# A change to a kernel

A Trainium2 kernel in raw Bass. Each change is traced through the code before it is run; then its result is given, and at the end why.

## The inputs

The reference program's inputs, by name, type and shape:

~~~text
x: float32 [32, 128, 128]
ctx_1024: float32 [32, 128, 128]
mask_BxSxS2_if1: int32 [32, 128, 128]
g_xattn: float32 [2]
g_ffn: float32 [2]
L0_xattn_Wg: float32 [128, 8]
L0_xattn_bg: float32 [8]
L0_xattn_W1: float32 [8, 128, 512]
L0_xattn_b1: float32 [8, 512]
L0_xattn_W2: float32 [8, 512, 128]
L0_xattn_b2: float32 [8, 128]
L0_ffn_router_w: float32 [128, 4]
L0_ffn_router_b: float32 [4]
L0_ffn_w1: float32 [4, 128, 512]
L0_ffn_w3: float32 [4, 128, 512]
L0_ffn_w2: float32 [4, 512, 128]
L1_xattn_Wq: float32 [128, 128]
L1_xattn_bq: float32 [128]
L1_xattn_Wk: float32 [128, 128]
L1_xattn_bk: float32 [128]
L1_xattn_Wv: float32 [128, 128]
L1_xattn_bv: float32 [128]
L1_xattn_Wo: float32 [128, 128]
L1_xattn_bo: float32 [128]
L1_ffn_w_gate: float32 [352, 128]
L1_ffn_w_up: float32 [352, 128]
L1_ffn_w_down: float32 [128, 352]
~~~

## The kernel

This version passes the check below. Parts that the changes do not touch are left out, as marked.

~~~python
import concourse.bass as bass
from concourse import mybir
from contextlib import ExitStack
fp32 = mybir.dt.float32
fp32r = mybir.dt.float32r
int32 = mybir.dt.int32
uint32 = mybir.dt.uint32
ALU = mybir.AluOpType
ACT = mybir.ActivationFunctionType
AX = mybir.AxisListType
P = 128
B, S, D = 32, 128, 128
TG = 4
NT = TG * S
NG = B // TG
E0, E1, F = 8, 4, 512
FC = F // P
N0, N1 = E0 * FC, E1 * FC
NC = N0 + N1
NE = E0 + E1
LAG = 3
H, DK = 16, 8
HB = 4
I1 = 352
BLK = 16
LN_EPS = 1e-5
BIG = 3.0e38
# ... lines 28 to 34 stand in the diff
def expert_order(first):
    order = []
    def down(n):
        order.append(("down", n))
# ... lines 39 to 45 stand in the diff
            order.append(("lo", n - 1))
        if n >= N0:
            if n > start:
                order.append(("swiglu", n - 1))
            if n > start + 1:
                order.append(("lo", n - 2))
# ... lines 52 to 55 left out
    for n in range(N0):
        slot(n, 0)
        if first and n % FC == 0 and n < N0 - FC:
            order.extend([("split", 2 * (n // FC + 1)), ("split", 2 * (n // FC + 1) + 1)])
        if first and n >= N0 - 6:
            order.extend([("split", 2 * E0 + 2 * (n - N0 + 6)), ("split", 2 * E0 + 2 * (n - N0 + 6) + 1)])
    order.append(("lo", N0 - 1))
    for n in range(N0 - LAG, N0):
        down(n)
    order += [("half", 0), ("back", 0), ("ln", 1), ("half", 0), ("lnx", 1), ("xnT", 1), ("logits", 1), ("half", 0)]
    for n in range(N0, NC):
        slot(n, N0)
        order += {2: [("ctxT", 0)], 4: [("logits", 0)], 7: [("ln", 0)], 8: [("lnx", 0)], 10: [("xnT", 0)]}.get(n - N0, [])
    order += [("swiglu", NC - 1), ("lo", NC - 2), ("lo", NC - 1), ("half", 0)]
    for n in range(NC - LAG, NC):
# ... lines 71 to 109 stand in the diff
    for step in expert_order(first):
        if step[0] == "half":
            if layer1:
                order += l1.pop(half, [])
            half += 1
        elif experts and (prep or step not in PREP):
# ... lines 116 to 120 left out
def numbered(order, steps):
    return {step: n for n, step in enumerate(s for s in order if s[0] in steps)}
def flamingo_kernel(nc, x, ctx, mask, g_xattn, g_ffn, Wg, bg, W1, b1, W2, b2, rw, rb, w1, w3, w2,
                    Wq, bq, Wk, bk, Wv, bv, Wo, bo, w_gate, w_up, w_down, out):
    ex = ExitStack()
    with ex:
        def sb(name, shape, dt=fp32):
            return ex.enter_context(nc.sbuf_tensor(name, shape, dt))
        def sem(name):
            return ex.enter_context(nc.semaphore(name))
        W1_hi, W1_lo = sb("W1_hi", [P, E0, F], fp32r), sb("W1_lo", [P, E0, F], fp32r)
        W2_hi, W2_lo = sb("W2_hi", [P, E0, F], fp32r), sb("W2_lo", [P, E0, F], fp32r)
        w1_hi, w1_lo = sb("w1_hi", [P, E1, F], fp32r), sb("w1_lo", [P, E1, F], fp32r)
        w3_hi, w3_lo = sb("w3_hi", [P, E1, F], fp32r), sb("w3_lo", [P, E1, F], fp32r)
        w2_hi, w2_lo = sb("w2_hi", [P, E1, F], fp32r), sb("w2_lo", [P, E1, F], fp32r)
# ... lines 136 to 142 stand in the diff
        bq_pad, bk_pad = sb("bq_pad", [P, HB]), sb("bk_pad", [P, HB])
        bv_bc, bo_bc = sb("bv_bc", [P, P]), sb("bo_bc", [P, P])
        wgT, wuT, wdT = sb("wgT", [P, I1]), sb("wuT", [P, I1]), sb("wdT", [P, 3, P])
        ident = sb("ident", [P, P])
        iota = sb("iota", [P, TG, E0])
        tg, g_raw = sb("tg", [P, 4]), sb("g_raw", [P, 4])
        minus_half = sb("minus_half", [P, TG])
        xin, x1, xmid, xatt = (sb(n, [P, TG, D]) for n in ("xin", "x1", "xmid", "xatt"))
        nat = sb("nat", [P, TG, D])
        ctxT0 = sb("ctxT0", [P, NT])
        xn_hi = [sb(f"xn_hi{i}", [P, NT], fp32r) for i in range(2)]
        xn_lo = [sb(f"xn_lo{i}", [P, NT], fp32r) for i in range(2)]
        h32 = [sb(f"h32_{i}", [P, NT]) for i in range(3)]
        h_hi = [sb(f"h_hi{i}", [P, NT], fp32r) for i in range(4)]
# ... lines 157 to 162 stand in the diff
        gates = [sb(f"gates{i}", [P, TG, 8]) for i in range(2)]
        mx, ix, ixf = sb("mx", [P, TG, 8]), sb("ix", [P, TG, 8], uint32), sb("ixf", [P, TG, 2])
        gd, gt, gw = sb("gd", [P, TG]), sb("gt", [P, TG]), sb("gw", [P, TG, 2])
        oh = sb("oh", [P, TG, 8])
        ctx1, mask_sb = sb("ctx1", [P, 2, D]), sb("mask_sb", [P, 2, S], int32)
        nx = sb("nx", [P, 2, D])
# ... lines 169 to 187 stand in the diff
        consts_made, ident_made, wsplit_hi, wsplit = sem("consts_made"), sem("ident_made"), sem("wsplit_hi"), sem("wsplit")
        setup_step, gains_made, bias_made = sem("setup_step"), sem("gains_made"), sem("bias_made")
        l1w_loaded, wquant_made, l1w_made = sem("l1w_loaded"), sem("wquant_made"), sem("l1w_made")
        x_loaded, ctx_loaded = sem("x_loaded"), sem("ctx_loaded")
        up_done, gate_done, upf_done, down_done = sem("up_done"), sem("gate_done"), sem("upf_done"), sem("down_done")
        relu_done, silu_done, swiglu_done = sem("relu_done"), sem("silu_done"), sem("swiglu_done")
        hi_done, lo_done = sem("hi_done"), sem("lo_done")
        z_full, z_emptied = sem("z_full"), sem("z_emptied")
        combine_done, acc_added = sem("combine_done"), sem("acc_added")
        stats0, ve0_made, rstd0_done, ln0_done = sem("stats0"), sem("ve0_made"), sem("rstd0_done"), sem("ln0_done")
        xnhi_done = sem("xnhi_done")
        gate_diff, gate_tanh, gates_done = sem("gate_diff"), sem("gate_tanh"), sem("gates_done")
        dve_l0, dve_prep, dve_l1, zeros_made = sem("dve_l0"), sem("dve_prep"), sem("dve_l1"), sem("zeros_made")
# ... lines 201 to 207 stand in the diff
        xatt_free = [sem(f"xatt_free{j}") for j in range(TG)]
        x_v = x.rearrange("(g j) s d -> g s j d", j=TG)
        ctx_v = ctx.rearrange("(g j) s d -> g s j d", j=TG)
        def row_bc(v, n):
            return v.rearrange("(a n) -> a n", a=1).broadcast_to([P, n])
        pieces = []
        for e in range(E0):
            pieces.append((W1[e], W1_hi[:, e, :], W1_lo[:, e, :]))
# ... lines 216 to 222 left out
        gate_nat = big[:, 1, 0:3 * P].rearrange("p (w n) -> p w n", w=3)
        up_nat = big[:, 2, 0:3 * P].rearrange("p (w n) -> p w n", w=3)
        down_nat = big[:, 3, 0:I1]
# ... lines 226 to 229 left out
        def m_round(g, k):
            return g * (N_M // 2) + (M_SETUP + k) // 2
        m_at = numbered(iteration(), M_STEPS)
# ... lines 233 to 246 left out
        def _(sp):
            def load_piece(k):
                if k >= 4:
                    sp.wait_ge(stage_free, k - 3)
                dst = big[:, k % 4, :]
                src = pieces[k][0]
                if len(src.shape) == 3:
                    dst = dst.rearrange("p (c n) -> p c n", c=FC)
                sp.dma_start(dst, src).then_inc(staged[k % 4], 16)
# ... lines 256 to 259 left out
            sp.dma_start(bg_bc[:, :], row_bc(bg, E0)).then_inc(small_loaded, 16)
            sp.dma_start(bias_rows[0:N0, :], b1.rearrange("e (c p) -> (e c) p", p=P)).then_inc(small_loaded, 16)
            sp.dma_start(bias_rows[N0:N0 + E0, :], b2).then_inc(small_loaded, 16)
# ... lines 263 to 267 left out
            sp.dma_start(bv_bc[:, :], row_bc(bv, P)).then_inc(small_loaded, 16)
# ... lines 269 to 271 left out
            def tile_loads(b, j):
                sp.dma_start(ctx1[:, j % 2, :], ctx[bass.ds(b, 1)].rearrange("a s d -> s (a d)")).then_inc(c1_loaded[j % 2], 16)
                sp.dma_start(mask_sb[:, j % 2, :], mask[bass.ds(b, 1)].rearrange("a s d -> s (a d)")).then_inc(mask_loaded[j % 2], 16)
# ... lines 275 to 311 left out
        def _(pool):
# ... lines 313 to 317 left out
            def walk(g, g1, order):
                for what, i in order:
                    if (what == "up" and i < N0) or what == "swiglu":
# ... lines 321 to 327 left out
                        nc.gpsimd.tensor_scalar(h_hi[i % 4][:, :], h32[i % 3][:, :], 1.0, 0.0, ALU.mult, ALU.add).then_inc(hi_done, 1)
                    elif what == "combine" and i not in (0, E0):
# ... lines 330 to 333 left out
                        nc.gpsimd.tensor_tensor(acc[:, :], acc[:, :], part[:, :], ALU.add).then_inc(acc_added, 1)
# ... lines 335 to 341 left out
                    elif what in ("a_ln", "f_ln"):
# ... lines 343 to 345 left out
                        nc.gpsimd.tensor_scalar_add(ve1[:, :], mv1[:, 1:2], LN_EPS).then_inc(ve1_made, 1)
                        pool.wait_ge(ve1_made, n)
                        nc.gpsimd.tensor_tensor(rstd1[:, :], ve1[:, :], minus_half[:, 0:1], ALU.pow).then_inc(rstd1_done, 1)
                    elif what == "rsum":
                        pool.wait_ge(rsum_done, g1 * H + (i + 1))
                        p = pr[i % 2].rearrange("p (h k) -> p h k", h=HB)
                        nc.gpsimd.tensor_tensor(p, p, rinv[:, i % 2, :].unsqueeze(2).broadcast_to([P, HB, S]), ALU.mult).then_inc(norm_done, 1)
            each_iteration(pool, walk, lambda: None)
        @block.scalar
        def _(act):
            def split_hi(k):
                act.wait_ge(staged[k % 4], 16 * (k // 4 + 1))
                nc.scalar.activation(pieces[k][1], big[:, k % 4, :], ACT.Copy).then_inc(wsplit_hi, 1)
            act.wait_ge(small_loaded, 16 * 10)
            nc.scalar.activation(tg[:, :], g_raw[:, :], ACT.Tanh).then_inc(gains_made, 1)
            nc.scalar.activation(rw_hi[:, :], rw_sb[:, :], ACT.Copy).then_inc(gains_made, 1)
            act.wait_ge(z_full, 1)
            nc.scalar.activation(biasT[:, :], Z[:, 0:N0 + E0], ACT.Copy).then_inc(z_emptied, 1)
            split_hi(0)
            split_hi(1)
            def layer1_weights():
                act.wait_ge(m_full, 1)
# ... lines 368 to 371 left out
                nc.scalar.activation(WoT[:, :], M[0][:, 3 * P:4 * P], ACT.Copy).then_inc(m_emptied[0], 1)
                for n, dst in ((1, wgT), (2, wuT)):
                    act.wait_ge(m_full, n + 1)
                    nc.scalar.activation(dst[:, :], M[n % 2][:, 0:I1], ACT.Copy).then_inc(m_emptied[n % 2], 1)
                act.wait_ge(m_full, 4)
                nc.scalar.activation(wdT[:, 0:2, :], M[1][:, 0:2 * P].rearrange("p (c n) -> p c n", n=P), ACT.Copy)
                nc.scalar.activation(wdT[0:I1 - 2 * P, 2, :], M[1][0:I1 - 2 * P, 2 * P:3 * P], ACT.Copy).then_inc(m_emptied[1], 1)
            def walk(g, g1, order):
                z_at = numbered(order, Z_STEPS)
                def m_use(step):
                    k = m_at[step]
                    act.wait_ge(m_full, m_number(g1, k) + 1)
                    return M[k % 2], m_emptied[k % 2]
                for what, i in order:
# ... lines 386 to 390 left out
                    elif what == "cbc":
                        act.wait_ge(z_full, nz + 1)
                        if past(g) or i >= 2:
                            act.wait_ge(combine_done, g * NE + (i - 1))
                        nc.scalar.activation(cbc[i % 2][:, :], Z[:, :], ACT.Copy).then_inc(z_emptied, 1)
                    elif what == "up" and i < N0:
# ... lines 397 to 403 stand in the diff
                        act.wait_ge(lo_done, g * NC + (i - 2))
                        nc.scalar.activation(h32[i % 3][:, :], U[2 * m % 3][:, :], ACT.Silu).then_inc(silu_done, 1)
                    elif what == "xnT":
                        act.wait_ge(z_full, nz + 1)
                        if i == 0 and (past(g) or g == 0):
                            act.wait_ge(up_done, g * N0 + N0)
                        if i == 1 and past(g):
                            act.wait_ge(upf_done, g * N1)
                        nc.scalar.activation(xn_hi[i][:, :], Z[:, :], ACT.Copy).then_inc(xnhi_done, 1)
                    elif what == "ctxT":
                        act.wait_ge(z_full, nz + 1)
                        nc.scalar.activation(ctxT0[:, :], Z[:, :], ACT.Copy).then_inc(z_emptied, 1)
                    elif what == "logits":
                        act.wait_ge(gate_diff, 2 * g + 3 if i == 0 else 2 * g + 2)
                        nc.scalar.activation(gt[:, :], gd[:, :], ACT.Tanh, scale=0.5).then_inc(gate_tanh, 1)
                    elif what == "a_cx":
                        bank, emptied = m_use(step)
                        nc.scalar.activation(cxT[i % 2][:, :], bank[:, 0:2 * P], ACT.Copy).then_inc(emptied, 1)
                    elif what in ("a_q", "a_k"):
                        bank, emptied = m_use(step)
                        dst, bias = (qT, bq_pad) if what == "a_q" else (kT, bk_pad)
                        for r in range(HB):
# ... lines 426 to 449 stand in the diff
                    elif what == "f_ht":
                        bank, emptied = m_use(step)
                        nc.scalar.activation(hqT[:, 0:2, :], bank[:, 0:2 * P].rearrange("p (c n) -> p c n", n=P), ACT.Copy)
                        nc.scalar.activation(hqT[0:I1 - 2 * P, 2, :], bank[0:I1 - 2 * P, 2 * P:3 * P], ACT.Copy).then_inc(emptied, 1)
            each_iteration(act, walk, layer1_weights)
        @block.vector
        def _(dve):
            def chain(semaphore, start):
                count = [0]
                def link(ins):
                    count[0] += 1
# ... lines 461 to 489 stand in the diff
            last_set.then_inc(consts_made, 1)
            for e in range(E0):
                nc.vector.memset(iota[:, :, e:e + 1], float(e))
            setup(nc.vector.memset(lg[1][:, :, E1:8], -BIG))
            dve.wait_ge(gains_made, 2)
            nc.vector.tensor_tensor(rw_lo[:, :], rw_sb[:, :], rw_hi[:, :].bitcast(fp32), ALU.subtract).then_inc(wsplit, 1)
            split_lo(0)
# ... lines 497 to 507 stand in the diff
                link0, n0 = chain(dve_l0, g * CHAIN0)
                linkp, np_ = chain(dve_prep, (g + 1) * CHAINP)
                link1, n1 = chain(dve_l1, g1 * CHAIN1 if g1 is not None else 0)
                def m_use(step):
                    k = m_at[step]
                    dve.wait_ge(m_full, m_number(g1, k) + 1)
                    return M[k % 2], m_emptied[k % 2], m_round(g1, k) + 1
                for what, i in order:
# ... lines 516 to 520 left out
                    elif what == "swiglu":
                        m = i - N0
                        dve.wait_ge(upf_done, g * N1 + (m + 1))
                        dve.wait_ge(silu_done, g * N1 + (m + 1))
                        nc.vector.tensor_tensor(h32[i % 3][:, :], U[(2 * m + 1) % 3][:, :], h32[i % 3][:, :], ALU.mult).then_inc(swiglu_done, 1)
                    elif what == "lo":
                        dve.wait_ge(hi_done, g * NC + (i + 1))
                        nc.vector.tensor_tensor(h_lo[i % 4][:, :], h32[i % 3][:, :], h_hi[i % 4][:, :].bitcast(fp32), ALU.subtract).then_inc(lo_done, 1)
                    elif what == "combine":
                        dve.wait_ge(down_done, g * NC + FC * (i + 1))
                        dve.wait_ge(z_emptied, z_number(g, z_at["cbc", i]) + 1)
                        if i in (0, E0):
                            dst = acc
                        else:
                            dst = part
# ... lines 536 to 538 left out
                        if i < E0:
                            ins = nc.vector.scalar_tensor_tensor(dst[:, :], Y[i % 2][:, :], biasT[:, N0 + i:N0 + i + 1], cbc[i % 2][:, :], ALU.add, ALU.mult)
                        else:
                            ins = nc.vector.tensor_tensor(dst[:, :], Y[i % 2][:, :], cbc[i % 2][:, :], ALU.mult)
                        ins.then_inc(combine_done, 1)
                    elif what == "back":
                        dve.wait_ge(z_full, nz + 1)
                        src, dst, c = (xin, x1, 0) if i == 0 else (x1, xmid, 2)
                        nc.vector.scalar_tensor_tensor(dst[:, :, :], Z[:, :].rearrange("p (j d) -> p j d", j=TG), tg[:, c:c + 1], src[:, :, :],
                                                       ALU.mult, ALU.add).then_inc(z_emptied, 1)
                        dve.wait_ge(z_emptied, nz + 1)
                    elif what == "ln":
                        src, link = (xin, linkp) if i == 0 else (x1, link0)
# ... lines 552 to 560 left out
                    elif what == "lnx":
                        src = xin if i == 0 else x1
# ... lines 563 to 568 left out
                    elif what == "xnT":
                        dve.wait_ge(xnhi_done, 2 * g + 3 if i == 0 else 2 * g + 2)
                        nc.vector.tensor_tensor(xn_lo[i][:, :], Z[:, :], xn_hi[i][:, :].bitcast(fp32), ALU.subtract).then_inc(z_emptied, 1)
                    elif what == "logits":
                        link, E, bias = (linkp, E0, bg_bc) if i == 0 else (link0, E1, rb_bc)
                        n = 2 * g + 3 if i == 0 else 2 * g + 2
                        dve.wait_ge(z_full, nz + 1)
                        nc.vector.tensor_tensor(lg[i][:, :, 0:E], Z[:, 0:TG * E].rearrange("p (j e) -> p j e", j=TG),
                                                bias[:, :].unsqueeze(1).broadcast_to([P, TG, E]), ALU.add).then_inc(z_emptied, 1)
# ... lines 578 to 585 left out
                        nc.vector.tensor_tensor(gd[:, :], mx[:, :, 0], mx[:, :, 1], ALU.subtract).then_inc(gate_diff, 1)
# ... lines 587 to 591 left out
                        for w, dst in ((0, gates[i]), (1, oh)):
                            link(nc.vector.tensor_tensor(dst[:, :, :], iota[:, :, :], ixf[:, :, w:w + 1].broadcast_to([P, TG, 8]), ALU.is_equal))
                            link(nc.vector.tensor_tensor(dst[:, :, :], dst[:, :, :], gw[:, :, w:w + 1].broadcast_to([P, TG, 8]), ALU.mult))
                        nc.vector.tensor_tensor(gates[i][:, :, :], gates[i][:, :, :], oh[:, :, :], ALU.add).then_inc(gates_done, 1)
                        dve.wait_ge(gates_done, n)
                    elif what in ("a_ln", "f_ln"):
                        src = xmid if what == "a_ln" else xatt
                        link1(nc.vector.bn_stats(bn1[:, :], src[:, i, :]))
                        dve.sem_inc(dve_passed, 1)
                        nc.vector.bn_aggr(mv1[:, :], bn1[:, :]).then_inc(stats1, 1)
                    elif what == "a_lnx":
                        dve.wait_ge(rstd1_done, g1 * 2 * TG + (i + 1))
                        nc.vector.tensor_scalar(nx[:, i % 2, :], xmid[:, i, :], mv1[:, 0:1], rstd1[:, 0:1], ALU.subtract, ALU.mult).then_inc(ln1_done, 1)
                    elif what == "cap":
                        dve.wait_ge(mask_loaded[i % 2], g1 * 32 + 16 * (i // 2 + 1))
                        nc.vector.tensor_scalar(cap_t[:, :], mask_sb[:, i % 2, :], 0, BIG, ALU.not_equal, ALU.mult).then_inc(cap_made, 1)
                        dve.wait_ge(cap_made, g1 * TG + (i + 1))
# ... lines 609 to 615 stand in the diff
                        nc.vector.scalar_tensor_tensor(p, bank[:, :].rearrange("p (h k) -> p h k", h=HB), DK ** -0.5,
                                                       cap[:, :].unsqueeze(1).broadcast_to([P, HB, S]), ALU.mult, ALU.min).then_inc(emptied, 1)
                        dve.wait_ge(emptied, n)
                        nc.vector.tensor_reduce(nmax[:, i % 2, :], p, AX.X, ALU.max, negate=True).then_inc(nmax_done, 1)
                    elif what == "rsum":
                        dve.wait_ge(exp_done, g1 * H + (i + 1))
                        nc.vector.reciprocal(rinv[:, i % 2, :], rsum[:, i % 2, :]).then_inc(rsum_done, 1)
                    elif what == "wo":
                        bank, emptied, n = m_use(step)
                        nc.vector.tensor_tensor(o_t[:, :], bank[:, 0:P], bo_bc[:, :], ALU.add).then_inc(emptied, 1)
                        dve.wait_ge(emptied, n)
# ... lines 627 to 644 stand in the diff
                assert n0[0] in (0, CHAIN0) and np_[0] in (0, CHAINP) and n1[0] in (0, CHAIN1), (n0[0], np_[0], n1[0])
            each_iteration(dve, walk, layer1_weights)
        @block.tensor
        def _(pe):
            def product(dst, w_hi, w_lo, x_hi, x_lo, start=True, stop=True):
                nc.tensor.matmul(dst, w_hi, x_hi, start=start, stop=False)
                nc.tensor.matmul(dst, w_hi, x_lo, start=False, stop=False)
                return nc.tensor.matmul(dst, w_lo, x_hi, start=False, stop=stop)
            pe.wait_ge(ident_made, 1)
            pe.wait_ge(small_loaded, 16 * 10)
            nc.tensor.transpose(Z[:, 0:N0 + E0], bias_rows[:, :], ident[0:N0 + E0, 0:N0 + E0]).then_inc(z_full, 1)
            def layer1_weights():
                pe.wait_ge(l1w_loaded, 16 * 17)
                for w in range(4):
                    ins = nc.tensor.transpose(M[0][:, w * P:(w + 1) * P], attw_nat[:, w, :], ident[:, :])
                ins.then_inc(m_full, 1)
                for n, src in ((1, gate_nat), (2, up_nat)):
                    pe.wait_ge(wquant_made, n)
                    if n == 2:
                        pe.wait_ge(m_emptied[0], 1)
                    for w in range(3):
                        rows = min(P, I1 - w * P)
                        ins = nc.tensor.transpose(M[n % 2][:, w * P:w * P + rows], src[0:rows, w, :], ident[0:rows, 0:rows])
                    ins.then_inc(m_full, 1)
                pe.wait_ge(wquant_made, 3)
                pe.wait_ge(m_emptied[1], 1)
# ... lines 671 to 673 left out
                ins.then_inc(m_full, 1)
            def walk(g, g1, order):
                z_at = numbered(order, Z_STEPS)
                def m_use(step):
                    k = m_at[step]
                    pe.wait_ge(m_emptied[k % 2], m_round(g1, k))
                    return M[k % 2]
                def m_made(use, *steps):
                    k = max((m_at[s] for s in steps if (m_at[s] - m_at[use]) % 2), default=None)
                    if k is not None:
                        pe.wait_ge(m_emptied[k % 2], m_round(g1, k) + 1)
                for what, i in order:
# ... lines 686 to 688 left out
                    if what == "cbc":
                        pe.wait_ge(gates_done, 2 * g + (1 if i < E0 else 2))
                        src, e = (gates[0], i) if i < E0 else (gates[1], i - E0)
                        for j in range(TG):
                            ins = nc.tensor.transpose(Z[:, j * P:(j + 1) * P], src[:, j, e:e + 1].broadcast_to([P, P]), ident[:, :])
                        ins.then_inc(z_full, 1)
                    elif what == "up" and i < N0:
                        e, c = i // FC, slice(i % FC * P, (i % FC + 1) * P)
                        if i == 0:
                            k = (Z_SETUP + 3) if isinstance(g, int) and g == 0 else z_number(g - 1, z_xnT) + 1
# ... lines 699 to 709 stand in the diff
                        if m == 0:
                            pe.wait_ge(z_emptied, z_number(g, z_at["xnT", 1]) + 1)
                        if isinstance(g, int) and g == 0 and m % FC == 0:
                            pe.wait_ge(stage_free, 2 * E0 + 3 * e + 2)
                        if m < 2:
# ... lines 715 to 720 stand in the diff
                        product(U[(2 * m + 1) % 3][:, :], w3_hi[:, e, c], w3_lo[:, e, c], xn_hi[1][:, :], xn_lo[1][:, :]).then_inc(upf_done, 1)
                    elif what == "down":
                        pe.wait_ge(lo_done, g * NC + (i + 1))
                        e, c = i // FC, i % FC
                        w_hi, w_lo, ee = (W2_hi, W2_lo, e) if i < N0 else (w2_hi, w2_lo, e - E0)
                        if isinstance(g, int) and g == 0 and c == 0:
                            pe.wait_ge(stage_free, 2 * e + 2 if i < N0 else 2 * E0 + 3 * ee + 3)
                        if c == 0 and (past(g) or e >= 2):
                            pe.wait_ge(combine_done, g * NE + (e - 1))
                        cs = slice(c * P, (c + 1) * P)
                        product(Y[e % 2][:, :], w_hi[:, ee, cs], w_lo[:, ee, cs], h_hi[i % 4][:, :], h_lo[i % 4][:, :],
                                start=(c == 0), stop=(c == FC - 1)).then_inc(down_done, 1)
                    elif what == "back":
                        pe.wait_ge(acc_added, g * (NE - 2) + (E0 - 1 if i == 0 else NE - 2))
# ... lines 735 to 755 left out
                    elif what == "a_cx":
                        bank = m_use(step)
                        pe.wait_ge(c1_loaded[i % 2], g1 * 32 + 16 * (i // 2 + 1))
                        nc.tensor.transpose(bank[:, 0:P], ctx1[:, i % 2, :], ident[:, :])
                        pe.wait_ge(ln1_done, g1 * TG + (i + 1))
                        nc.tensor.transpose(bank[:, P:2 * P], nx[:, i % 2, :], ident[:, :]).then_inc(m_full, 1)
                    elif what in ("a_q", "a_k"):
                        bank = m_use(step)
                        m_made(step, ("a_cx", i))
                        w, src = (WqT, cxT[i % 2][:, P:2 * P]) if what == "a_q" else (WkT, cxT[i % 2][:, 0:P])
                        for r in range(HB):
                            ins = nc.tensor.matmul(bank[:, r * P:(r + 1) * P], w[:, r, :], src, start=True, stop=True)
                        ins.then_inc(m_full, 1)
                    elif what == "a_v":
                        bank = m_use(step)
                        nc.tensor.matmul(bank[:, 0:P], cxT[i % 2][:, 0:P], WvT[:, :], start=True, stop=True).then_inc(m_full, 1)
                    elif what == "s":
                        bank = m_use(step)
                        j, r = i // HB, i % HB
                        m_made(step, ("a_q", j), ("a_k", j))
                        rows = slice(32 * r, 32 * r + DK)
                        for h in range(HB):
                            c = slice(h * P, (h + 1) * P)
                            ins = nc.tensor.matmul(bank[:, c], qT[j % 2][rows, c], kT[j % 2][rows, c], start=True, stop=True)
                        ins.then_inc(m_full, 1)
                    elif what == "pt":
                        bank = m_use(step)
                        pe.wait_ge(norm_done, g1 * H + (i + 1))
                        for h in range(HB):
                            c = slice(h * P, (h + 1) * P)
# ... lines 786 to 805 stand in the diff
                        pe.wait_ge(xq_done, g1 * TG + (i + 1))
                        nc.tensor.transpose(bank[:, 0:P], xnf[:, :], ident[:, :]).then_inc(m_full, 1)
                    elif what in ("f_g", "f_u"):
                        bank = m_use(step)
                        m_made(step, ("f_xt", i))
                        nc.tensor.matmul(bank[:, 0:I1], xqT[:, :], (wgT if what == "f_g" else wuT)[:, :], start=True, stop=True).then_inc(m_full, 1)
                    elif what == "f_ht":
                        bank = m_use(step)
                        pe.wait_ge(hq_done, g1 * TG + (i + 1))
                        for w in range(3):
                            cols = min(P, I1 - w * P)
                            ins = nc.tensor.transpose(bank[0:cols, w * P:(w + 1) * P], hh[:, w * P:w * P + cols], ident[:, :])
                        ins.then_inc(m_full, 1)
                    elif what == "f_dn":
                        bank = m_use(step)
                        m_made(step, ("f_ht", i))
                        for w in range(3):
                            rows = min(P, I1 - w * P)
                            ins = nc.tensor.matmul(bank[:, 0:P], hqT[0:rows, w, :], wdT[0:rows, w, :], start=(w == 0), stop=(w == 2))
                        ins.then_inc(m_full, 1)
# ... lines 826 to 845 left out
~~~

## The check

Each version is built for the chip and then run in the instruction-level simulator with its race detector on. The run must end, and the outputs must be finite and agree with the reference within bounds. A version can fail by a data race, a semaphore race, a deadlock, NaN or inf, wrong values, a read of memory that it has not written, or a refusal by the build. The simulator fills memory that was never written with NaN and refuses most reads of bytes that still belong to an earlier tile. The race detector takes semaphore waits and drains, with what follows from them, as order. Queue order serves between TensorE's matmuls and transposes, except in the row-tile case below; on another engine it does not order a compute instruction's write after an earlier compute instruction's read, whatever the distance. It also counts as data races, when nothing orders them, two engines on one PSUM bank and 32-partition quadrant, reads included; two matmuls from different row tiles of one tiling mode into one bank and quadrant; and two Pool instructions in which different Q7 cores both read or both write the same 16 partitions, the cores being counted from each operand's start partition. A wait on an engine's compute instruction covers its earlier compute instructions. Most reads of SBUF or PSUM bytes last written under another tensor's name are refused, padding included.

## Change 1, to the kernel above

~~~diff
--- before.py
+++ after.py
@@ -28,7 +28,7 @@
 MASKED = -1.0e9
 C_ROUND = 1.5 * 2.0 ** 22
 NUDGE = 1.0 - 2.0 ** -22
-N_M = TG * 23
+N_M = TG * 18
 N_Z = 19
 Z_SETUP, M_SETUP = 1, 4
 CHAIN0, CHAINP, CHAIN1 = 8, 8, 92
@@ -39,7 +39,7 @@
         if n % FC == FC - 1:
             order.append(("combine", n // FC))
     def slot(n, start):
-        if n % FC == 0:
+        if n % FC == 2:
             order.append(("cbc", n // FC))
         order.append(("up", n))
         if n < N0 and n > start:
@@ -71,39 +71,35 @@
         down(n)
     order += [("half", 0), ("back", 1)]
     return order
+QPARTS = 4
 PREP = [("ctxT", 0), ("logits", 0), ("ln", 0), ("lnx", 0), ("xnT", 0)]
 Z_STEPS = {"cbc", "xnT", "ctxT", "logits", "back"}
-M_STEPS = {"a_cx", "a_q", "a_k", "a_v", "s", "pt", "pv", "ot", "wo", "f_xt", "f_g", "f_u", "f_ht", "f_dn"}
+M_STEPS = {"a_cx", "a_q", "a_k", "a_v", "s", "pt", "wo", "f_xt", "f_g", "f_u", "f_ht", "f_dn"}
 def attention_order():
     at = {}
     def put(h, *step):
         at.setdefault(h, []).append(step)
     for j in range(TG):
         t = 3 + 15 * j
-        put(t - 3, "a_ln", j)
-        put(t - 1, "a_lnx", j)
-        put(t, "a_cx", j)
-        put(t + 1, "a_q", j)
-        put(t + 2, "a_k", j)
-        put(t + 2, "a_v", j)
-        put(t + 3, "cap", j)
+        for h, what in ((-3, "a_ln"), (-1, "a_lnx"), (1, "a_cx"), (2, "a_q"), (3, "a_k"), (9, "a_v"), (3, "cap"), (25, "ot"), (27, "wo")):
+            put(t + h, what, j)
         for r in range(HB):
-            u, s = j * HB + r, t + 4 + 3 * r + (r > 1)
-            put(s, "s", u)
-            put(s + 3, "rsum", u)
-            put(s + 5, "pt", u)
-            put(s + 7, "pv", u)
-        put(t + 23, "ot", j)
-        put(t + 25, "wo", j)
+            u, first = j * HB + r, t + 4 + 3 * r + (r > 1)
+            put(first, "s", u)
+            for h in range(HB):
+                put(first + 1 + h // 2, "exp", u * HB + h)
+            put(first + 3, "rsum", u)
+            put(first + 5, "pt", u)
+            put(first + 7, "pv", u)
     for j in range(TG):
-        t = 68 + 6 * j + (j == 3)
-        put(t - 2, "f_ln", j) if j < 3 else put(t, "f_ln", j)
-        put(t + 1, "f_x", j)
-        put(t + 4, "f_xt", j)
-        put(t + 5, "f_g", j)
-        put(t + 5, "f_u", j)
-        put(t + 8, "f_ht", j)
-        put(t + 10, "f_dn", j)
+        t = 66 + 7 * j
+        put(t, "f_ln", j)
+        for part in range(QPARTS):
+            put(t + 1 + part, "f_x", j * QPARTS + part)
+        for h, what in ((5, "f_xt"), (6, "f_g"), (6, "f_u"), (10, "f_ht"), (12, "f_dn")):
+            put(t + h, what, j)
+        for part in range(QPARTS):
+            put(t + 6 + part, "f_h", j * QPARTS + part)
     return at
 def iteration(first=False, layer1=True, prep=True, experts=True):
     order, half, l1 = [], 0, attention_order()
@@ -136,7 +132,6 @@
         rw_sb, rw_hi, rw_lo = sb("rw_sb", [P, E1]), sb("rw_hi", [P, E1], fp32r), sb("rw_lo", [P, E1], fp32r)
         Wg_sb = sb("Wg_sb", [P, E0])
         bg_bc, rb_bc = sb("bg_bc", [P, E0]), sb("rb_bc", [P, E1])
-        bias_rows = sb("bias_rows", [N0 + E0, P])
         biasT = sb("biasT", [P, N0 + E0])
         WqT, WkT = sb("WqT", [P, HB, P]), sb("WkT", [P, HB, P])
         WvT, WoT = sb("WvT", [P, P]), sb("WoT", [P, P])
@@ -157,6 +152,7 @@
         h_lo = [sb(f"h_lo{i}", [P, NT], fp32r) for i in range(4)]
         cbc = [sb(f"cbc{i}", [P, NT]) for i in range(2)]
         acc, part = sb("acc", [P, NT]), sb("part", [P, NT])
+        bias_rows = acc[0:N0 + E0, 0:P]
         bn0, mv0 = sb("bn0", [P, TG, 6]), sb("mv0", [P, TG, 2])
         ve0, rstd0 = sb("ve0", [P, TG]), sb("rstd0", [P, TG])
         lg = [sb(f"lg{i}", [P, TG, 8]) for i in range(2)]
@@ -169,19 +165,21 @@
         cxT = [sb(f"cxT{i}", [P, 2 * P]) for i in range(2)]
         qT = [sb(f"qT{i}", [P, HB * P]) for i in range(2)]
         kT = [sb(f"kT{i}", [P, HB * P]) for i in range(2)]
-        V = [sb(f"V{i}", [P, P]) for i in range(2)]
+        Vr = sb("Vr", [P, HB, P])
         cap, cap_t = sb("cap", [P, S]), sb("cap_t", [P, S])
         big = ex.enter_context(nc.sbuf_tensor("big", [P, 4, NT], fp32))
         pr, pT = [big[:, 0, :], big[:, 1, :]], [big[:, 2, :], big[:, 3, :]]
         nmax, rsum, rinv = (sb(n, [P, 2, HB]) for n in ("nmax", "rsum", "rinv"))
-        O, OT, o_t = sb("O", [P, P]), sb("OT", [P, P]), cap_t
+        OT, o_t = sb("OT", [P, P]), cap_t
         bn1, mv1, ve1, rstd1 = sb("bn1", [P, 6]), sb("mv1", [P, 2]), sb("ve1", [P, 1]), sb("rstd1", [P, 1])
         xnf, xqT = sb("xnf", [P, P]), sb("xqT", [P, P])
         sg, hh, hqT = sb("sg", [P, I1]), sb("hh", [P, I1]), sb("hqT", [P, 3, P])
         qv, qm = sb("qv", [P, I1]), sb("qm", [P, I1])
-        q_amax, q_scale, q_rcp = (sb(n, [P, I1 // BLK]) for n in ("q_amax", "q_scale", "q_rcp"))
+        room_h = (qv[:, :], qm[:, :], *(sb(n, [P, I1 // BLK])[:, :] for n in ("q_amax", "q_scale", "q_rcp")))
+        room_x = (nx[:, 0, :], nx[:, 1, :], *(sb(n, [P, P // BLK])[:, :] for n in ("x_amax", "x_scale", "x_rcp")))
         U = [ex.enter_context(nc.psum_tensor(f"U{i}", [P, NT], fp32)) for i in range(3)]
         Y = [ex.enter_context(nc.psum_tensor(f"Y{i}", [P, NT], fp32)) for i in range(2)]
+        OA = U[2]
         Z = ex.enter_context(nc.psum_tensor("Z", [P, NT], fp32))
         M = [ex.enter_context(nc.psum_tensor(f"M{i}", [P, NT], fp32)) for i in range(2)]
         small_loaded, staged, stage_free = sem("small_loaded"), [sem(f"staged{i}") for i in range(4)], sem("stage_free")
@@ -201,7 +199,7 @@
         m_full, m_emptied = sem("m_full"), [sem(f"m_emptied{i}") for i in range(2)]
         c1_loaded, mask_loaded = [sem(f"c1_loaded{i}") for i in range(2)], [sem(f"mask_loaded{i}") for i in range(2)]
         stats1, ve1_made, rstd1_done, ln1_done = sem("stats1"), sem("ve1_made"), sem("rstd1_done"), sem("ln1_done")
-        cap_made = sem("cap_made")
+        cap_made, oa_full, oa_emptied = sem("cap_made"), sem("oa_full"), sem("oa_emptied")
         nmax_done, exp_done, rsum_done, norm_done = sem("nmax_done"), sem("exp_done"), sem("rsum_done"), sem("norm_done")
         pool_passed, dve_passed = sem("pool_passed"), sem("dve_passed")
         xq_done, hq_done = sem("xq_done"), sem("hq_done")
@@ -397,7 +395,7 @@
                         act.wait_ge(up_done, g * N0 + (i + 1))
                         if past(g) or i >= 3:
                             act.wait_ge(lo_done, g * NC + (i - 2))
-                        nc.scalar.activation(h32[i % 3][:, :], U[i % 3][:, :], ACT.Relu, bias=biasT[:, i:i + 1]).then_inc(relu_done, 1)
+                        nc.scalar.activation(h32[i % 3][:, :], U[i % 2][:, :], ACT.Relu, bias=biasT[:, i:i + 1]).then_inc(relu_done, 1)
                     elif what == "up":
                         m = i - N0
                         act.wait_ge(gate_done, g * N1 + (m + 1))
@@ -426,24 +424,26 @@
                             done = nc.scalar.activation(dst[i % 2][:, r * P:(r + 1) * P], bank[:, r * P:(r + 1) * P],
                                                         ACT.Identity, bias=bias[:, r:r + 1])
                         done.then_inc(emptied, 1)
-                    elif what == "s":
-                        act.wait_ge(nmax_done, g1 * H + (i + 1))
-                        for r in range(HB):
-                            p = pr[i % 2][:, r * S:(r + 1) * S]
-                            done = nc.scalar.activation(p, p, ACT.Exp, bias=nmax[:, i % 2, r:r + 1], accum_out=rsum[:, i % 2, r:r + 1])
-                        done.then_inc(exp_done, 1)
+                    elif what == "exp":
+                        u, r = i // HB, i % HB
+                        if r == 0:
+                            act.wait_ge(nmax_done, g1 * H + (u + 1))
+                        p = pr[u % 2][:, r * S:(r + 1) * S]
+                        done = nc.scalar.activation(p, p, ACT.Exp, bias=nmax[:, u % 2, r:r + 1], accum_out=rsum[:, u % 2, r:r + 1])
+                        if r == HB - 1:
+                            done.then_inc(exp_done, 1)
                     elif what == "pt":
                         bank, emptied = m_use(step)
                         nc.scalar.activation(pT[i % 2], bank[:, :], ACT.Copy).then_inc(emptied, 1)
-                    elif what == "pv":
+                    elif what == "ot":
+                        act.wait_ge(oa_full, g1 * TG + (i + 1))
+                        for q in range(HB):
+                            rows = slice(32 * q, 32 * q + 32)
+                            done = nc.scalar.activation(OT[rows, :], OA[rows, q * P:(q + 1) * P], ACT.Copy)
+                        done.then_inc(oa_emptied, 1)
+                    elif what == "f_xt":
                         bank, emptied = m_use(step)
-                        r = i % HB
-                        nc.scalar.activation(O[:, :].rearrange("p (i w) -> p i w", i=HB)[:, :, r * DK:(r + 1) * DK],
-                                             bank[:, 0:HB * DK].rearrange("p (i d) -> p i d", i=HB), ACT.Copy).then_inc(emptied, 1)
-                    elif what in ("ot", "f_xt"):
-                        bank, emptied = m_use(step)
-                        dst = OT if what == "ot" else xqT
-                        nc.scalar.activation(dst[:, :], bank[:, 0:P], ACT.Copy).then_inc(emptied, 1)
+                        nc.scalar.activation(xqT[:, :], bank[:, 0:P], ACT.Copy).then_inc(emptied, 1)
                     elif what == "f_g":
                         bank, emptied = m_use(step)
                         nc.scalar.activation(sg[:, :], bank[:, 0:I1], ACT.Silu).then_inc(emptied, 1)
@@ -461,29 +461,31 @@
                     ins.then_inc(semaphore, 1)
                     dve.wait_ge(semaphore, start + count[0])
                 return link, count
-            def quantise(t, link, finish):
+            def quantise(part, t, room, link, finish):
                 rows, n = t.shape[0], t.shape[1]
                 nb = n // BLK
-                tb = t.rearrange("p (b k) -> p b k", k=BLK)
-                v, m = qv[0:rows, 0:n], qm[0:rows, 0:n]
-                vb = v.rearrange("p (b k) -> p b k", k=BLK)
-                amax, scale, rcp = (a[0:rows, 0:nb] for a in (q_amax, q_scale, q_rcp))
-                link(nc.vector.tensor_reduce(amax, tb, AX.X, ALU.max, apply_absolute_value=True))
-                link(nc.vector.tensor_scalar(scale, amax, 1.0 / 6.0, 1e-12, ALU.mult, ALU.max))
-                link(nc.vector.reciprocal(rcp, scale))
-                link(nc.vector.tensor_scalar(rcp, rcp, NUDGE, None, ALU.mult))
-                link(nc.vector.tensor_tensor(vb, tb, rcp.unsqueeze(2).broadcast_to([rows, nb, BLK]), ALU.mult))
-                link(nc.vector.tensor_single_scalar(m.bitcast(int32), v.bitcast(int32), 0x7F800000, ALU.bitwise_and))
-                link(nc.vector.tensor_scalar(m, m, C_ROUND, C_ROUND, ALU.mult, ALU.max))
-                link(nc.vector.tensor_tensor(v, v, m, ALU.add))
-                link(nc.vector.tensor_tensor(v, v, m, ALU.subtract))
-                finish(nc.vector.tensor_tensor(tb, vb, scale.unsqueeze(2).broadcast_to([rows, nb, BLK]), ALU.mult))
+                v, m, amax, scale, rcp = (a[0:rows, 0:w] for a, w in zip(room, (n, n, nb, nb, nb)))
+                tb, vb = (a.rearrange("p (b k) -> p b k", k=BLK) for a in (t, v))
+                if part == 0:
+                    link(nc.vector.tensor_reduce(amax, tb, AX.X, ALU.max, apply_absolute_value=True))
+                    link(nc.vector.tensor_scalar(scale, amax, 1.0 / 6.0, 1e-12, ALU.mult, ALU.max))
+                    link(nc.vector.reciprocal(rcp, scale))
+                    link(nc.vector.tensor_scalar(rcp, rcp, NUDGE, None, ALU.mult))
+                elif part == 1:
+                    link(nc.vector.tensor_tensor(vb, tb, rcp.unsqueeze(2).broadcast_to([rows, nb, BLK]), ALU.mult))
+                    link(nc.vector.tensor_single_scalar(m.bitcast(int32), v.bitcast(int32), 0x7F800000, ALU.bitwise_and))
+                elif part == 2:
+                    link(nc.vector.tensor_scalar(m, m, C_ROUND, C_ROUND, ALU.mult, ALU.max))
+                    link(nc.vector.tensor_tensor(v, v, m, ALU.add))
+                else:
+                    link(nc.vector.tensor_tensor(v, v, m, ALU.subtract))
+                    finish(nc.vector.tensor_tensor(tb, vb, scale.unsqueeze(2).broadcast_to([rows, nb, BLK]), ALU.mult))
             def split_lo(k):
                 dve.wait_ge(wsplit_hi, k + 1)
                 _, hi, lo = pieces[k]
                 nc.vector.tensor_tensor(lo, big[:, k % 4, :], hi.bitcast(fp32), ALU.subtract).then_inc(stage_free, 1)
             setup, _ = chain(setup_step, 0)
-            for dst in (WqT, WkT):
+            for dst in (WqT, WkT, Vr):
                 nc.vector.memset(dst[:, :, :], 0.0)
             for dst in (bq_pad, bk_pad):
                 last_set = nc.vector.memset(dst[:, :], 0.0)
@@ -497,11 +499,14 @@
             split_lo(1)
             def layer1_weights():
                 dve.wait_ge(l1w_loaded, 16 * 17)
-                for nat_w in (gate_nat, up_nat):
-                    quantise(nat_w[:, 0:2, :].rearrange("p w n -> p (w n)"), setup, setup)
-                    quantise(nat_w[0:I1 - 2 * P, 2, :], setup, lambda ins: ins.then_inc(wquant_made, 1))
-                    dve.wait_ge(wquant_made, 1 if nat_w is gate_nat else 2)
-                quantise(down_nat, setup, lambda ins: ins.then_inc(wquant_made, 1))
+                for n, nat_w in enumerate((gate_nat, up_nat)):
+                    for part in range(QPARTS):
+                        quantise(part, nat_w[:, 0:2, :].rearrange("p w n -> p (w n)"), room_h, setup, setup)
+                    for part in range(QPARTS):
+                        quantise(part, nat_w[0:I1 - 2 * P, 2, :], room_h, setup, lambda ins: ins.then_inc(wquant_made, 1))
+                    dve.wait_ge(wquant_made, n + 1)
+                for part in range(QPARTS):
+                    quantise(part, down_nat, room_h, setup, lambda ins: ins.then_inc(wquant_made, 1))
                 dve.wait_ge(wquant_made, 3)
             def walk(g, g1, order):
                 z_at = numbered(order, Z_STEPS)
@@ -609,7 +614,9 @@
                         link1(nc.vector.tensor_scalar_add(cap[:, :], cap_t[:, :], MASKED))
                     elif what == "a_v":
                         bank, emptied, _ = m_use(step)
-                        nc.vector.tensor_tensor(V[i % 2][:, :], bank[:, 0:P], bv_bc[:, :], ALU.add).then_inc(emptied, 1)
+                        at_r = bass.AP(Vr, 0, [Vr[:, :, :].ap[0], [P + DK, HB], [HB * DK, HB], [1, DK]])
+                        src, bias = (v.rearrange("p (q r d) -> p r q d", q=HB, r=HB) for v in (bank[:, 0:P], bv_bc[:, :]))
+                        nc.vector.tensor_tensor(at_r, src, bias, ALU.add).then_inc(emptied, 1)
                     elif what == "s":
                         bank, emptied, n = m_use(step)
                         p = pr[i % 2].rearrange("p (h k) -> p h k", h=HB)
@@ -627,18 +634,24 @@
                         dve.wait_ge(xatt_free[i], 16 * (g1 + 1))
                         link1(nc.vector.scalar_tensor_tensor(xatt[:, i, :], o_t[:, :], tg[:, 1:2], xmid[:, i, :], ALU.mult, ALU.add))
                     elif what == "f_x":
-                        dve.wait_ge(rstd1_done, g1 * 2 * TG + (TG + i + 1))
-                        link1(nc.vector.tensor_scalar(xnf[:, :], xatt[:, i, :], mv1[:, 0:1], rstd1[:, 0:1], ALU.subtract, ALU.mult))
-                        quantise(xnf[:, :], link1, lambda ins: ins.then_inc(xq_done, 1))
-                        dve.wait_ge(xq_done, g1 * TG + (i + 1))
+                        j, qpart = i // QPARTS, i % QPARTS
+                        if qpart == 0:
+                            dve.wait_ge(rstd1_done, g1 * 2 * TG + (TG + j + 1))
+                            link1(nc.vector.tensor_scalar(xnf[:, :], xatt[:, j, :], mv1[:, 0:1], rstd1[:, 0:1], ALU.subtract, ALU.mult))
+                        quantise(qpart, xnf[:, :], room_x, link1, lambda ins: ins.then_inc(xq_done, 1))
+                        if qpart == QPARTS - 1:
+                            dve.wait_ge(xq_done, g1 * TG + (j + 1))
                     elif what == "f_u":
                         bank, emptied, n = m_use(step)
                         k = m_at["f_g", i]
                         dve.wait_ge(m_emptied[k % 2], m_round(g1, k) + 1)
                         nc.vector.tensor_tensor(hh[:, :], bank[:, 0:I1], sg[:, :], ALU.mult).then_inc(emptied, 1)
                         dve.wait_ge(emptied, n)
-                        quantise(hh[:, :], link1, lambda ins: ins.then_inc(hq_done, 1))
-                        dve.wait_ge(hq_done, g1 * TG + (i + 1))
+                    elif what == "f_h":
+                        j, qpart = i // QPARTS, i % QPARTS
+                        quantise(qpart, hh[:, :], room_h, link1, lambda ins: ins.then_inc(hq_done, 1))
+                        if qpart == QPARTS - 1:
+                            dve.wait_ge(hq_done, g1 * TG + (j + 1))
                     elif what == "f_dn":
                         bank, emptied, _ = m_use(step)
                         nc.vector.scalar_tensor_tensor(xatt[:, i, :], bank[:, 0:P], tg[:, 3:4], xatt[:, i, :], ALU.mult, ALU.add).then_inc(emptied, 1)
@@ -699,11 +712,11 @@
                             pe.wait_ge(z_emptied, k)
                         if isinstance(g, int) and g == 0 and i % FC == 0:
                             pe.wait_ge(stage_free, 2 * e + 1)
-                        if i >= 3:
-                            pe.wait_ge(relu_done, g * N0 + (i - 2))
+                        if i >= 2:
+                            pe.wait_ge(relu_done, g * N0 + (i - 1))
                         elif past(g):
                             pe.wait_ge(swiglu_done, g * N1)
-                        product(U[i % 3][:, :], W1_hi[:, e, c], W1_lo[:, e, c], xn_hi[0][:, :], xn_lo[0][:, :]).then_inc(up_done, 1)
+                        product(U[i % 2][:, :], W1_hi[:, e, c], W1_lo[:, e, c], xn_hi[0][:, :], xn_lo[0][:, :]).then_inc(up_done, 1)
                     elif what == "up":
                         m = i - N0
                         e, c = m // FC, slice(m % FC * P, (m % FC + 1) * P)
@@ -715,6 +728,8 @@
                             pe.wait_ge(relu_done, g * N0 + N0)
                         else:
                             pe.wait_ge(swiglu_done, g * N1 + (m - 1))
+                        if m == 1 and g1 is not None:
+                            pe.wait_ge(oa_emptied, g1 * TG + TG)
                         product(U[2 * m % 3][:, :], w1_hi[:, e, c], w1_lo[:, e, c], xn_hi[1][:, :], xn_lo[1][:, :]).then_inc(gate_done, 1)
                         if m >= 1:
                             pe.wait_ge(silu_done, g * N1 + m)
@@ -786,20 +801,19 @@
                             ins = nc.tensor.transpose(bank[:, c], pr[i % 2][:, c], ident[:, :])
                         ins.then_inc(m_full, 1)
                     elif what == "pv":
-                        bank = m_use(step)
                         j, r = i // HB, i % HB
-                        m_made(step, ("pt", i), ("a_v", j))
-                        for h in range(HB):
-                            at = (HB * h + r) * DK
-                            ins = nc.tensor.matmul(bank[:, h * DK:(h + 1) * DK], pT[i % 2][:, h * P:(h + 1) * P], V[j % 2][:, at:at + DK], start=True, stop=True)
-                        ins.then_inc(m_full, 1)
-                    elif what == "ot":
-                        bank = m_use(step)
-                        m_made(step, *(("pv", HB * i + r) for r in range(HB)))
-                        nc.tensor.transpose(bank[:, 0:P], O[:, :], ident[:, :]).then_inc(m_full, 1)
+                        if r == 0 and j == 0:
+                            pe.wait_ge(swiglu_done, g * N1)
+                        elif r == 0:
+                            pe.wait_ge(oa_emptied, g1 * TG + j)
+                        k = m_at["pt", i]
+                        pe.wait_ge(m_emptied[k % 2], m_round(g1, k) + 1)
+                        ins = nc.tensor.matmul(OA[:, :], Vr[:, r, :], pT[i % 2], start=(r == 0), stop=(r == HB - 1))
+                        if r == HB - 1:
+                            ins.then_inc(oa_full, 1)
                     elif what == "wo":
                         bank = m_use(step)
-                        m_made(step, ("ot", i))
+                        pe.wait_ge(oa_emptied, g1 * TG + (i + 1))
                         nc.tensor.matmul(bank[:, 0:P], OT[:, :], WoT[:, :], start=True, stop=True).then_inc(m_full, 1)
                     elif what == "f_xt":
                         bank = m_use(step)
~~~

### Trace

1. Hunks in order.
- `N_M` becomes `TG * 18`, and cbc moves from `n % FC == 0` to `== 2`.
- `attention_order` is re-timed: a_v goes from t+2 to t+9, ot to t+25, wo to t+27. "exp", split f_x and f_h are new, and pv and ot leave `M_STEPS`.
- `bias_rows` becomes `acc[0:40, 0:P]`.
- `V[2]` becomes one zeroed `Vr`, `O` goes, and quantise gets two scratch rooms.
- `OA = U[2]`, with new semaphores `oa_full` and `oa_emptied`.
- ACT: relu reads `U[i % 2]`, exp is split, ot copies four quadrants, the pv copy goes.
- DVE: quantise has four parts, and a_v writes `at_r`.
- PE: up uses `U[i % 2]` with a tighter relu wait, m == 1 waits on `oa_emptied`, and pv accumulates in OA.

2. `N_M`: per tile there are a_cx, a_q, a_k, a_v (4), s (4), pt (4), wo (1) and f_xt, f_g, f_u, f_ht, f_dn (5), which makes 18. The total is 72, and `N_M // 2` = 36 rounds per bank, so parity holds across iterations. `CHAIN1` per tile: cap 1, wo 1, f_x 1 + 9 and f_h 9 make 21, plus the bn_stats links 2, so 23; times 4 is 92. It agrees.

3. cbc at slot 4e+2. `N_Z` is still 12 + 2 + 1 + 2 + 2 = 19. The first `down` of expert e follows its `up`, and the combine comes only after four downs, so it still follows the cbc. ACT's cbc e waits for combine e-2, which both queues hold earlier. This closes on `dve.wait_ge(z_emptied, z_number(g, z_at["cbc", i]) + 1)`.

4. `bias_rows` inside `acc`. Forty rows by 128 columns are loaded by DMA under the name acc, and PE reads them after `pe.wait_ge(small_loaded, 16 * 10)`. The first other writer, combine 0, waits on `down_done`, a PE increment later in that queue, so the overwrite is ordered after the read.

5. U banks. Up i writes `U[i % 2]`, whose last reader is relu i-2. `pe.wait_ge(relu_done, g * N0 + (i - 1))` means relus 0 to i-2 are finished. For i = 0 and 1, `swiglu_done` at g*N1 covers the previous use. Gate m = 0 uses U[0] and m = 0 upf uses U[1], after all the relus.

6. Are the values of the new pv right? `at_r` puts element (r, q, d) at r·136 + 32q + d, which is `Vr[:, r, 32q + 8r + d]`; the largest is 408 + 96 + 7 = 511, inside the 512-element row. The source column is 32q + 8r + d, head 4q + r. `OA[m, h*P + query]` sums `Vr[k, r, m]` times pT over r, so rows 32h to 32h+31 of column block h hold heads 4h + r. ACT ot copies exactly these diagonal blocks into OT. Zeros elsewhere come from the memset. Start is at r == 0 only and the whole bank is one group, which suits the PSUM page of the Trainium skill on `first_mm`. The values hold if the order holds.

7. Is overwriting the single Vr safe against the previous tile? The last pv of tile j is at first + 7 = t+14+7 = t+21. a_v of j+1 is at t+24, and DVE writes only after `m_full` for that a_v matmul, a PE instruction after the pv. Ordered.

8. Is reading Vr ordered after a_v's write? Old pv had `m_made(step, ("pt", i), ("a_v", j))`. New pv waits only on `k = m_at["pt", i]` and, at r == 0, on `swiglu_done` or `oa_emptied`. Take j = 0, t = 3.
- Half 12 holds a_v and then pt 0 (first + 5 = 12); pv 0 is at half 14. s 1 was at half 10, and s 2 is at half 14 but put after pv 0.
- So if a_v is M number k, pt 0 is k+1, on the other bank. PE's `m_use` for pt waits for number k-1 (s 1). pv waits for number k+1, emptied by ACT. Number k, `then_inc(emptied, 1)` on DVE, is awaited first by s 2, after pv 0.

9. Could another wait carry it?
- ACT's pt copy waits only on `m_full`. ACT's earlier exp 1 waits on `nmax_done` from s 1, before a_v in the DVE queue.
- pt 0 on PE waits for `norm_done`, from rsum 0 at half 10, also before a_v. pt 1 at half 15 waits for norm 1, whose DVE rsum at half 13 follows a_v, but that comes after pv 0.
- The expert steps could help through `lo_done` in down i, at a lag of `LAG = 3` slots, with lo i issued in slot i+1. Passing code put steps up to half 97, with five halves outside the 48 slots, so a slot carries about two halves. Slot 7's latest down, 4, needs lo 4 from slot 5, while a_v sits in slot 6. Up 7 needs relu 5, which itself needs only lo 2.
- `oa_emptied` for j ≥ 1 comes from ACT ot, whose wait is on PE's `oa_full`.

Nothing orders DVE's write of Vr before the first pv matmul of a tile. Lines 52 to 55 are left out, but the gap is two halves against a lag of several.

10. Remaining place: the m == 1 wait. PE's gate m = 1 waits for `oa_emptied` at g1*TG + 4. With two halves per slot, slots 0 to 31 take halves 0 to 63, three follow (64 to 66), slot 32 takes 67 and 68, and up 33 stands before half 69. pv 15 is at 62 + 7 = 69 and ot 3 at 48 + 25 = 73. Both would then stand behind that wait: PE's own pv 15 is later in its queue, and ACT's ot 3 follows the silu that needs `gate_done`. That is a hang, resting on the half placement in the lines left out.

11. Quantise rooms: f_x works in `nx` and the x scratch, f_h in qv/qm. `nx` is last read by the a_cx transposes; DVE's f_x at half 67 comes after s 15's `m_full`, a later PE event, so that reuse is ordered.

12. Weighing. The unordered Vr write and read occur in the first attention tile (halves 12 to 14), well before the gate wait near half 69 of the same iteration. The race follows mostly from printed lines; the hang also leans on unseen ones and is reached later. Forecast: the detector reports DVE's a_v write to Vr against PE's pv 0 read.

Verdict before the run: it fails with a data race (chance of passing: 4 in 100).

### Result

The version failed with a data race.

~~~text
RaceCondition: Single-core race (core 0)
READ(Vr) without proper synchronization with prior op WRITE(Vr) which is DVE instruction #281, but this READ is only synchronized with DVE instructions through #279.
Prior Instruction I-3794 : DVE TensorTensor wait:S[m_full]>=R[DVE_tmp_3791] out=[dt.float32@Vr_set:[[512, 128], [136, 4], [32, 4], [1, 8]]] in=[dt.float32@M1_set:[[512, 128], [8, 4], [32, 4], [1, 8]], dt.float32@bv_bc_set:[[128, 128], [8, 4], [32, 4], [1, 8]]] op=AluOpType.add  update:S[m_emptied1]++1
Current Instruction I-6827 :  PE Matmult wait:S[m_emptied0]>=R[PE_tmp_6824] out=[dt.float32@U2_set:[[512, 128], [1, 512]]] in=[dt.float32@big_set+1024:[[2048, 128], [1, 512]], dt.float32@Vr_set:[[512, 128], [1, 128]]] start_tensor_calc=True stop_tensor_calc=False tile_size=(128, 128) tile_position=(0, 0) 
~~~

## Trying a fix

Step 8 found it: READ(Vr) is PE's pv 0, WRITE(Vr) DVE #281, the a_v add; its wait reaches only `m_emptied0`, while the add raises `m_emptied1`. The pv must await both. Step 10's later hang needs ot 3 before up 33, so tiles tighten to 14 halves.

~~~diff
--- before.py
+++ after.py
@@ -81,6 +81,6 @@
         at.setdefault(h, []).append(step)
     for j in range(TG):
-        t = 3 + 15 * j
-        for h, what in ((-3, "a_ln"), (-1, "a_lnx"), (1, "a_cx"), (2, "a_q"), (3, "a_k"), (9, "a_v"), (3, "cap"), (25, "ot"), (27, "wo")):
+        t = 3 + 14 * j
+        for h, what in ((-3, "a_ln"), (-1, "a_lnx"), (1, "a_cx"), (2, "a_q"), (3, "a_k"), (9, "a_v"), (3, "cap"), (23, "ot"), (27, "wo")):
             put(t + h, what, j)
         for r in range(HB):
@@ -807,6 +807,6 @@
                         elif r == 0:
                             pe.wait_ge(oa_emptied, g1 * TG + j)
-                        k = m_at["pt", i]
-                        pe.wait_ge(m_emptied[k % 2], m_round(g1, k) + 1)
+                        for k in (m_at["pt", i], m_at["a_v", j]):
+                            pe.wait_ge(m_emptied[k % 2], m_round(g1, k) + 1)
                         ins = nc.tensor.matmul(OA[:, :], Vr[:, r, :], pT[i % 2], start=(r == 0), stop=(r == HB - 1))
                         if r == HB - 1:
~~~

Each pv now awaits both its pT copy and the Vr add. With t = 45 for tile 3, pv 15 stands at half 66 and ot 3 at 68, likely just before up 33. The next tile's first pv, t+25, follows ot at t+23, and its a_v, t+23, follows the last pv at t+21. `N_M` and `CHAIN1` keep their totals. The risk is an order in left-out lines that relied on 15 halves, or another hidden race. Chance of passing: 77 in 100.

The patched version passed the check.

The run confirms that the race is gone and that the retimed order ends with right values; the patched version was not run on a chip. The `m_at["a_v", j]` wait cures it. For r above 0 it repeats what r == 0 already awaited. The 14-half spacing together with ot at t+23 answers step 10's hang, which rests on left-out lines; the spacing alone would put ot 3 at half 70, after up 33. No run tested that hunk alone. It gives up one half of room per tile.

## Why change 1 failed

The rule agrees with the overview page of the Trainium skill: engines synchronise only through semaphores. In the kernel before the change `m_made(step, ("pt", i), ("a_v", j))`, with `m_use`, covered both banks, and taking pv out of `M_STEPS` removed both calls. On a chip nothing in the failing version stops PE from reading stale values or the initial zeros in `Vr`, so a run there is exposed too.

The trace in hindsight. Step 8 decided it: a_v and pt 0 on opposite banks, with only pt's bank awaited.

Step 9's lag argument and all of step 10's half placement rest on lines left out. Step 10's hang was not run, since the race was reported first. On that placement the patched version does not have it: pv 15 falls at half 66 instead of 69 and ot 3 at 68 instead of 73, both before up 33. The gate wait for `oa_emptied` still stands and is met. The passing run also bears out steps 4 to 7 and 11 in the simulator.

To carry over. When a matmul stops using a rotating PSUM bank, list every producer that the removed bank waits covered, and check by bank parity that each SBUF operand is still ordered after its own writer, by a wait on it or by what follows from another wait.
